# A change to a kernel

A Trainium2 kernel in raw Bass. Each change is traced through the code before it is run; then its result is given, and at the end why.

## The inputs

From the reference program:

~~~python
kernel_name = 'mk_decoder_preln_d1_seqx_r8_0b6122'
~~~

The reference program's inputs, by name, type and shape:

~~~text
x: float32 [4, 256, 128]
ctx_1024: float32 [4, 1601, 128]
L0_attn_P_q: float32 [16, 128, 64]
L0_attn_P_k: float32 [16, 128, 64]
L0_attn_P_v: float32 [16, 128, 64]
L0_attn_P_o: float32 [16, 128, 64]
L0_xattn_Wq: float32 [128, 1024]
L0_xattn_bq: float32 [1024]
L0_xattn_Wk: float32 [128, 1024]
L0_xattn_bk: float32 [1024]
L0_xattn_Wv: float32 [128, 1024]
L0_xattn_bv: float32 [1024]
L0_xattn_Wo: float32 [1024, 128]
L0_xattn_bo: float32 [128]
L0_xattn_ln_gamma: float32 [128]
L0_xattn_ln_beta: float32 [128]
L0_ffn_w_gate: int32 [384, 128]
L0_ffn_w_up: int32 [384, 128]
L0_ffn_w_down: int32 [128, 384]
~~~

## The kernel

This version passes the check below. Parts that the changes do not touch are left out, as marked.

~~~python
from contextlib import ExitStack
import concourse.bass as bass
from concourse import mybir
ALU = mybir.AluOpType
ACT = mybir.ActivationFunctionType
AX = mybir.AxisListType
F32 = mybir.dt.float32
F32R = mybir.dt.float32r
BF16 = mybir.dt.bfloat16
I32 = mybir.dt.int32
EPS = 1e-5
MASKED = -1e30
def decoder_layer(nc, x, ctx_t, pq_t, pk_t, pv, po, wq_t, wk_t, wq, wk, bq, bk, wv, bv, wo, bo, gamma, beta,
                  w_gate_t, w_up_t, w_down_t, out):
    B, SQ, D = x.shape
    SK = ctx_t.shape[2]
    DK, H = pq_t.shape[0] // 2, pq_t.shape[1] * 2
    HV = wv.shape[1]
    P = 128
    QT = SQ // P
    NP = H // 2
    NC = HV // P
    KT = -(-SK // P)
    KL = SK - (KT - 1) * P
    CH = 4
    CW = SK // CH
    CL = SK - (CH - 1) * CW
    SKP = SK + SK % 2
    HID = w_gate_t.shape[1]
    HT = HID // P
    TEMP = 1.0 / float(DK) ** 0.5
    SHARP = float(DK) ** 0.5
    NU = H * QT
    NJ = NP * QT
    TG = -(-KT // 4)
    N_REST = 10
    NV = KT * 2
    with ExitStack() as ctx:
        def sb(name, shape, dt=F32):
            return ctx.enter_context(nc.sbuf_tensor(name, shape, dt))
        def pb(name, shape):
            return ctx.enter_context(nc.psum_tensor(name, shape, F32))
        def sem(name):
            return ctx.enter_context(nc.semaphore(name))
        w_pv = sb("w_pv", [P, HV])
        w_po = sb("w_po", [P, NC, D])
        w_wo = sb("w_wo", [P, NC, D])
        wv_hi = sb("wv_hi", [P, HV], F32R)
        wv_lo = sb("wv_lo", [P, HV], F32R)
        qk_self = sb("qk_self", [P, H, D])
        qk_cross = sb("qk_cross", [P, H, D])
        qbias = sb("qbias", [P, H])
        ub = sb("ub", [P, H])
        t0 = sb("t0", [P, H])
        bv_c = sb("bv_c", [P, NC])
        bo_in = sb("bo_in", [P, D])
        bo_all = sb("bo_all", [P, D])
        gamma_all = sb("gamma_all", [P, D])
        beta_all = sb("beta_all", [P, D])
        gate_w = sb("gate_w", [P, HID])
        up_w = sb("up_w", [P, HID])
        down_w = sb("down_w", [P, HT, D])
        ident = sb("ident", [P, P])
        ident_b = sb("ident_b", [P, P], BF16)
        mask_b = sb("mask_b", [P, P], BF16)
        nhalf = sb("nhalf", [P, QT])
        x_in = sb("x_in", [P, QT, D])
        x1 = sb("x1", [P, QT, D])
        x2 = sb("x2", [P, QT, D])
        xn = [sb(f"xn{k}", [P, QT, D]) for k in range(3)]
        xt = [sb(f"xt{k}", [P, SQ]) for k in range(3)]
        spare = sb("spare", [P, 1])
        stats = sb("stats", [P, QT, 6])
        mv = sb("mv", [P, QT, 2])
        var = sb("var", [P, QT])
        rstd = sb("rstd", [P, QT])
        ctx_raw = sb("ctx_raw", [P, SKP])
        ctx_hi = sb("ctx_hi", [P, SKP], F32R)
        ctx_lo = sb("ctx_lo", [P, SKP], F32R)
        vals = sb("vals", [P, KT, HV])
        qs = sb("qs", [P, 2, 2 * SQ])
        es = sb("es", [P, 2, P + SQ])
        junk = sb("junk", [P, 2, QT, P])
        nmx = sb("nmx", [P, H, QT])
        nmx8 = sb("nmx8", [P, H, QT])
        sums_s = sb("sums_s", [P, QT, H])
        diag_s = sb("diag_s", [P, QT, H])
        rsum_s = sb("rsum_s", [P, QT, H])
        wdiag = sb("wdiag", [P, QT, H])
        o_self_t = sb("o_self_t", [P, NC, P])
        tterm = sb("tterm", [P, QT, H])
        tterm8 = sb("tterm8", [P, QT, H])
        q_hi = sb("q_hi", [P, 2, 2 * SQ], F32R)
        q_lo = sb("q_lo", [P, 2, 2 * SQ], F32R)
        mx4 = sb("mx4", [P, CH])
        mx3 = sb("mx3", [P, 1])
        nb = sb("nb", [P, 1])
        ebias = sb("ebias", [P, 2])
        probs = sb("probs", [P, 2, SK])
        sums = sb("sums", [P, 8, 3])
        sum1 = sb("sum1", [P, 2])
        rsum = sb("rsum", [P, 2])
        rwide = sb("rwide", [P, 2, DK])
        o_self = probs[:, :, 0:HV]
        probs_t = sb("probs_t", [P, 2, 2, KT, P])
        wide_wq, wide_wk, wide_bq, wide_bk = (
            probs_t[:, :, :, :, :].rearrange("p j a i q -> p (j a i q)")[:, i * HV:(i + 1) * HV] for i in range(4))
        rt = sb("rt", [P, P])
        attn_t = sb("attn_t", [P, NP, SQ])
        y = sb("y", [P, QT, D])
        h_e = sb("h_e", [P, HT, SQ])
        h_act = sb("h_act", [P, HT, SQ])
        fin = sb("fin", [P, QT, D])
        stage = vals[:, :, :].rearrange("p k v -> p (k v)")
        st_pq, st_pk, st_wq, st_wk = (
            stage[:, i * NP * D:(i + 1) * NP * D].rearrange("p (h d) -> p h d", h=NP) for i in range(4))
        w_wv = stage[:, 4 * H * D:4 * H * D + HV]
        ints = stage[:, 4 * H * D + HV:4 * H * D + HV + 3 * HID].bitcast(I32)
        gate_int, up_int = ints[:, 0:HID], ints[:, HID:2 * HID]
        down_int = ints[:, 2 * HID:3 * HID].rearrange("p (c d) -> p c d", c=HT)
        bv_wide = stage[:, 4 * H * D + HV + 3 * HID:4 * H * D + 2 * HV + 3 * HID].rearrange("p (c n) -> p c n", c=NC)
        ps_s = pb("ps_s", [P, CH, 512])
        ps_t = [pb("ps_t0", [P, 512]), pb("ps_t1", [P, 512])]
        ps_o = pb("ps_o", [P, 512])
        ps_m = pb("ps_m", [P, 512])
        ps_h = [ps_o, ps_m]
        w_self = sem("w_self")
        w_cross = sem("w_cross")
        w_bias = sem("w_bias")
        bias_mul = sem("bias_mul")
        w_in = sem("w_in")
        x_got = sem("x_got")
        ctx_got = sem("ctx_got")
        out_put = sem("out_put")
        consts = sem("consts")
        fold_mm = sem("fold_mm")
        bias_done = sem("bias_done")
        fold_cp = sem("fold_cp")
        prep = sem("prep")
        dve_step = sem("dve_step")
        wvhi_done = sem("wvhi_done")
        ctxhi_done = sem("ctxhi_done")
        ctxlo_done = sem("ctxlo_done")
        v_mm = sem("v_mm")
        v_cp = sem("v_cp")
        var_done = sem("var_done")
        rstd_done = sem("rstd_done")
        xn_done = [sem(f"xn_done{k}") for k in range(3)]
        xt_mm = [sem(f"xt_mm{k}") for k in range(3)]
        xt_cp = [sem(f"xt_cp{k}") for k in range(3)]
        qs_mm = sem("qs_mm")
        qs_cp = sem("qs_cp")
        logit_mm = sem("logit_mm")
        nmax_done = sem("nmax_done")
        es_done = sem("es_done")
        diag_done = sem("diag_done")
        vs_mm = sem("vs_mm")
        os_done = sem("os_done")
        ot_mm = sem("ot_mm")
        ot_cp = sem("ot_cp")
# ... lines 161 to 186 left out
        PRE_STEPS = 3
        FIRST_STEPS, SELF_STEPS, CROSS_STEPS, TAIL_STEPS = 2, 20, 129, 22
        NX = 3
        AV_CUT = (KT + 1) // 2
        V_HEAD = [0, 0] + [1] * (H - 2)
        V_OUT = (2, 1, 2, 3)
        V_ROWS, V_SCORES = 1, 1
        LAST_HIDDEN = 11
        assert sum(V_HEAD) + sum(V_OUT) + V_ROWS + V_SCORES + 2 == NV
        def batches(eng, self_part, cross_part, tail):
            self_part(0, False)
            with eng.Fori(1, B) as b:
                cross_part(b - 1, b)
                self_part(b, True)
            cross_part(B - 1, None)
            tail(B - 1)
        def v_bank(k):
            return ps_s[:, 2 + k % 2, :] if k < NV - 2 else (ps_o, ps_m)[k - (NV - 2)][:, :]
        @block.sync
        def _(sp):
            def load(s, dst, src):
                sp.dma_start(dst, src).then_inc(s, 16)
            def load_x(b):
                sp.dma_start(x_in[:, :, :], x[b].rearrange("(t p) d -> p t d", p=P)).then_inc(x_got, 16)
            def load_ctx(b):
                sp.dma_start(ctx_raw[:, 0:SK], ctx_t[b]).then_inc(ctx_got, 16)
            load_x(0)
            load(w_self, st_pq, pq_t)
            load(w_self, st_pk, pk_t)
            load(w_cross, st_wq, wq_t)
            load(w_cross, st_wk, wk_t)
            load(w_cross, w_wv, wv)
            load_ctx(0)
            rest = [
                (w_pv[:, :], pv), (w_po[:, :, :], po.rearrange("(c p) d -> p c d", p=P)),
                (w_wo[:, :, :], wo.rearrange("(c p) d -> p c d", p=P)),
                (bv_c[:, :], bv), (bo_in[:, :], bo.partition_broadcast(P)),
                (gamma_all[:, :], gamma.partition_broadcast(P)), (beta_all[:, :], beta.partition_broadcast(P)),
                (gate_int, w_gate_t), (up_int, w_up_t), (down_int, w_down_t.rearrange("(c p) d -> p c d", p=P)),
            ]
            assert len(rest) == N_REST
            for dst, src in rest:
                load(w_in, dst, src)
            for dst, src in ((wide_wq, wq), (wide_wk, wk), (wide_bq, bq.partition_broadcast(P)),
                             (wide_bk, bk.partition_broadcast(P))):
                load(w_bias, dst, src)
            with sp.Fori(1, B) as b:
                sp.wait_ge(x1_done, b)
                load_x(b)
                sp.wait_ge(ctxlo_done, b)
                load_ctx(b)
        @block.gpsimd
        def _(pool):
            pool.memset(ident[:, :], 0.0).then_inc(consts, 1)
            pool.memset(mask_b[:, :], 0.0).then_inc(consts, 1)
            pool.memset(nhalf[:, :], -0.5)
            pool.memset(ctx_raw[:, SK:SKP], 0.0)
            pool.wait_ge(consts, 2)
            pool.affine_select(out=ident[:, :], in_=ident[:, :], compare_op=ALU.not_equal, fill=1.0, base=0,
                               pattern=[[-1, P]], channel_multiplier=1).then_inc(consts, 1)
            pool.affine_select(out=mask_b[:, :], in_=mask_b[:, :], compare_op=ALU.is_ge, fill=MASKED, base=0,
                               pattern=[[-1, P]], channel_multiplier=1).then_inc(consts, 1)
            pool.wait_ge(consts, 4)
            pool.tensor_copy(ident_b[:, :], ident[:, :]).then_inc(consts, 1)
            pool.wait_ge(var_done, 1)
            pool.tensor_tensor(rstd[:, :], var[:, :], nhalf[:, :], ALU.pow).then_inc(rstd_done, 1)
            pool.wait_ge(w_bias, 64)
            pool.tensor_tensor(wide_wk, wide_wk, wide_bq, ALU.mult).then_inc(bias_mul, 1)
            pool.tensor_tensor(wide_wq, wide_wq, wide_bk, ALU.mult).then_inc(bias_mul, 1)
            pool.wait_ge(bias_mul, 2)
            pool.tensor_tensor(wide_bq, wide_bq, wide_bk, ALU.mult).then_inc(bias_mul, 1)
            with pool.Fori(1, 4 * B) as k:
                pool.wait_ge(var_done, k + 1)
                pool.tensor_tensor(rstd[:, :], var[:, :], nhalf[:, :], ALU.pow).then_inc(rstd_done, 1)
        @block.tensor
        def _(pe):
            pe.wait_ge(consts, 5)
            for g in range(4):
                pe.wait_ge(w_self if g < 2 else w_cross, 32 if g < 2 else 48)
                wa, wb = (st_pq, st_pk) if g < 2 else (st_wq, st_wk)
                if g >= 2:
                    pe.wait_ge(fold_cp, g - 1)
                for j in range(4):
                    for a in range(2):
                        rows, p = slice(a * DK, (a + 1) * DK), 4 * (g % 2) + j
                        mm = pe.matmul(ps_s[:, 2 * (g % 2) + a, j * D:(j + 1) * D], wa[rows, p, :], wb[rows, p, :],
                                       start=True, stop=True)
                mm.then_inc(fold_mm, 1)
            def fold_bias():
                pe.wait_ge(prep, 2)
                pe.wait_ge(w_in, 16 * N_REST)
                for c in range(NC):
                    mm = pe.matmul(ps_o[:, 0:D], bv_wide[:, c, :], w_wo[:, c, :], start=(c == 0), stop=(c == NC - 1))
                mm.then_inc(fold_mm, 1)
                pe.wait_ge(fold_cp, 4)
                pe.wait_ge(wvhi_done, 1)
            def transpose_rows(k, b):
                pe.wait_ge(xn_done[k], b + 1)
                for t in range(QT):
                    mm = pe.transpose(ps_m[:, t * P:(t + 1) * P], xn[k][:, t, :], ident[:, :])
                mm.then_inc(xt_mm[k], 1)
            def project_out(b):
                pe.wait_ge(attn_done, b * NJ + NJ)
                for t in range(QT):
                    for c in range(NP):
                        mm = pe.matmul(ps_o[:, t * P:(t + 1) * P], attn_t[:, c, t * P:(t + 1) * P], w_wo[:, c, :],
                                       start=(c == 0), stop=(c == NP - 1))
                mm.then_inc(y_mm, 1)
            def gate_up(b, c):
                bank = ps_h[c % 2]
                if c == 0:
                    pe.wait_ge(xt_cp[2], b + 1)
                if c >= 2:
                    pe.wait_ge(hact_done, b * HT + (c - 1))
                pe.matmul(bank[:, 0:SQ], gate_w[:, c * P:(c + 1) * P], xt[2][:, :], start=True, stop=True)
                pe.matmul(bank[:, SQ:2 * SQ], up_w[:, c * P:(c + 1) * P], xt[2][:, :], start=True,
                          stop=True).then_inc(ffn_mm, 1)
            def down(b):
                pe.wait_ge(hact_done, b * HT + HT)
                for t in range(QT):
                    for c in range(HT):
                        mm = pe.matmul(ps_o[:, t * P:(t + 1) * P], h_act[:, c, t * P:(t + 1) * P], down_w[:, c, :],
                                       start=(c == 0), stop=(c == HT - 1))
                mm.then_inc(down_mm, 1)
            def tail(b):
                project_out(b)
                transpose_rows(2, b)
                for c in range(HT):
                    gate_up(b, c)
                down(b)
            def values(b, first, n):
                for k in range(first, first + n):
                    i, half = k // 2, k % 2
                    rows = P if i < KT - 1 else KL
                    keys, cols = slice(i * P, i * P + rows), slice(half * 512, half * 512 + 512)
                    if k == 0:
                        pe.wait_ge(ctxhi_done, b + 1)
                        pe.wait_ge(ctxlo_done, b + 1)
                    if k >= 2:
                        pe.wait_ge(v_cp, b * NV + (k - 1))
                    if k == NV - 2:
                        pe.wait_ge(t_done, b + 1)
                    if k == NV - 1:
                        pe.wait_ge(qlo_done, b * NP + 1)
                    dst = v_bank(k)[0:rows, :]
                    pe.matmul(dst, ctx_hi[:, keys], wv_hi[:, cols], start=True, stop=False)
                    pe.matmul(dst, ctx_hi[:, keys], wv_lo[:, cols], start=False, stop=False)
                    pe.matmul(dst, ctx_lo[:, keys], wv_hi[:, cols], start=False, stop=True).then_inc(v_mm, 1)
            def self_q(b, p, follows):
                if p >= 2:
                    pe.wait_ge(qs_cp, b * NP + (p - 1))
                elif follows:
                    pe.wait_ge(pt_act if p == 0 else pt_dve, b * NU * 2)
                for a in range(2):
                    mm = pe.matmul(ps_t[p % 2][:, a * SQ:(a + 1) * SQ], qk_self[:, 2 * p + a, :], xt[0][:, :],
                                   start=True, stop=True)
                mm.then_inc(qs_mm, 1)
            def self_part(b, follows):
                if not follows:
                    transpose_rows(0, b)
                    pe.wait_ge(fold_cp, 2)
                    pe.wait_ge(xt_cp[0], b + 1)
                    self_q(b, 0, follows)
                    fold_bias()
                for h in range(H):
                    if h % 2 == 0 and h // 2 + 1 < NP:
                        self_q(b, h // 2 + 1, follows)
                    values(b, sum(V_HEAD[:h]), V_HEAD[h])
                    pe.wait_ge(qs_cp, b * NP + (h // 2 + 1))
                    if h >= 2:
                        pe.wait_ge(es_done, b * H + (h - 1))
                    q = qs[:, (h // 2) % 2, (h % 2) * SQ:(h % 2 + 1) * SQ]
                    bank = ps_s[:, h % 2, :]
                    pe.matmul(bank[:, 0:P], q[:, 0:P], xt[0][:, 0:P], start=True, stop=False)
                    pe.matmul(bank[:, 0:P], ident_b[:, :], mask_b[:, :], start=False, stop=True)
                    pe.matmul(bank[:, P:P + SQ], q[:, P:SQ], xt[0][:, :], start=True, stop=False)
                    pe.matmul(bank[:, 2 * P:3 * P], ident_b[:, :], mask_b[:, :], start=False,
                              stop=True).then_inc(logit_mm, 1)
                    if follows and h == 1:
                        project_out(b - 1)
# ... lines 367 to 373 left out
                def self_values(t):
# ... lines 375 to 378 left out
                    for n in range(2):
                        mm = pe.matmul(ps_t[n][:, :], xt[0][:, t * P:(t + 1) * P], w_pv[:, n * 512:(n + 1) * 512],
                                       start=True, stop=True)
                    mm.then_inc(vs_mm, 1)
                def turn_self(t):
                    pe.wait_ge(os_done, b * QT + (t + 1))
                    if t == 0:
                        pe.wait_ge(es_done, b * H + H)
                    for c in range(NC):
                        mm = pe.transpose(ps_s[:, c // 4, (c % 4) * P:(c % 4 + 1) * P],
                                          o_self[:, t, c * P:(c + 1) * P], ident[:, :])
                    mm.then_inc(ot_mm, 1)
                def project_self(t):
                    pe.wait_ge(ot_cp, b * QT + (t + 1))
                    if t == 0:
                        if follows:
                            pe.wait_ge(fin_done, b)
                        else:
                            pe.wait_ge(fold_cp, 5)
                    for c in range(NC):
                        mm = pe.matmul(ps_o[:, t * P:(t + 1) * P], o_self_t[:, c, :], w_po[:, c, :],
                                       start=(c == 0), stop=(c == NC - 1))
                    mm.then_inc(ys_mm, 1)
                self_values(0)
                values(b, sum(V_HEAD) + sum(V_OUT[:0]), V_OUT[0])
# ... lines 404 to 413 left out
            def cross_part(b, nxt):
                transpose_rows(1, b)
                values(b, NV - 2 - V_SCORES - V_ROWS, V_ROWS)
                pe.wait_ge(xt_cp[1], b + 1)
                pe.wait_ge(bias_done, 1)
                for t in range(QT):
                    mm = pe.matmul(ps_o[:, t * H:(t + 1) * H], xt[1][:, t * P:(t + 1) * P], ub[:, :],
                                   start=True, stop=True)
                mm.then_inc(t_mm, 1)
                def cross_q(p):
                    for a in range(2):
                        mm = pe.matmul(ps_m[:, a * SQ:(a + 1) * SQ], qk_cross[:, 2 * p + a, :], xt[1][:, :],
                                       start=True, stop=True)
                    mm.then_inc(q_mm, 1)
                def scores(u):
                    p, t, a = u // 4, u // 2 % 2, u % 2
                    at = a * SQ + t * P
                    hi, lo = q_hi[:, p % 2, at:at + P], q_lo[:, p % 2, at:at + P]
                    pe.wait_ge(qhi_done, b * NP + (p + 1))
                    pe.wait_ge(qlo_done, b * NP + (p + 1))
                    if u == 0:
                        pe.wait_ge(v_cp, b * NV + NV - 2)
                    for c in range(CH):
                        if u > 0 and c != 1:
                            pe.wait_ge(exp_done, b * NU * NX + (NX * (u - 1) + max(c, 1)))
                        n = CW if c < CH - 1 else SKP - (CH - 1) * CW
                        keys, dst = slice(c * CW, c * CW + n), ps_s[:, c, 0:n]
                        pe.matmul(dst, hi, ctx_hi[:, keys], start=True, stop=False)
                        pe.matmul(dst, hi, ctx_lo[:, keys], start=False, stop=False)
                        pe.matmul(dst, lo, ctx_hi[:, keys], start=False, stop=True).then_inc(s_mm, 1)
                def transposes(u, groups):
                    for g in groups:
# ... lines 446 to 449 left out
                        for i in range(4 * g, min(4 * g + 4, KT)):
                            n = P if i < KT - 1 else KL
                            mm = pe.transpose(ps_t[g % 2][0:n, (i % 4) * P:(i % 4 + 1) * P],
                                              probs[:, u % 2, i * P:i * P + n], ident[:, :])
                        mm.then_inc(pt_mm, 1)
                def weigh(j, part):
                    p = j // QT
                    if part == 0:
                        pe.wait_ge(pt_act, b * NU * 2 + (4 * j + 3))
                        pe.wait_ge(pt_dve, b * NU * 2 + (4 * j + 3))
                        if j == 0:
                            pe.wait_ge(t_done, b + 1)
                        else:
                            pe.wait_ge(attn_done, b * NJ + j)
                    else:
                        pe.wait_ge(pt_act, b * NU * 2 + 4 * (j + 1))
                        pe.wait_ge(pt_dve, b * NU * 2 + 4 * (j + 1))
                    for i in range(0, AV_CUT) if part == 0 else range(AV_CUT, KT):
                        rows = P if i < KT - 1 else KL
                        for a in range(2):
                            at = (2 * p + a) * DK
                            mm = pe.matmul(ps_o[a * DK:(a + 1) * DK, 0:P], vals[0:rows, i, at:at + DK],
                                           probs_t[0:rows, j % 2, a, i, :], start=(i == 0), stop=(i == KT - 1),
                                           skip_group_check=True)
                    if part == 1:
                        mm.then_inc(av_mm, 1)
                def turn_weights(j):
                    pe.wait_ge(rwide_done, b * NJ + (j + 1))
                    if j > 0:
                        pe.wait_ge(rt_cp, b * NJ + j)
                    pe.wait_ge(qlo_done, b * NP + min((2 * j + 2) // 4 + 1, NP))
                    pe.transpose(ps_m[:, 0:P], rwide[:, :, :].rearrange("p a k -> p (a k)"),
                                 ident[:, :]).then_inc(rt_mm, 1)
                cross_q(0)
                values(b, NV - 2 - V_SCORES, V_SCORES)
                scores(0)
                values(b, NV - 2, 2)
                for u in range(NU):
                    if u + 1 < NU:
                        scores(u + 1)
                    if u == 0:
                        pe.wait_ge(v_cp, b * NV + NV)
                    if u == NU - 1:
# ... lines 493 to 500 left out
                    if u % 4 == 1 and u // 4 + 1 < NP:
                        if u > 4:
                            pe.wait_ge(rt_cp, b * NJ + (u // 2))
                        cross_q(u // 4 + 1)
                if nxt is not None:
                    pe.wait_ge(rt_cp, b * NJ + (NJ - 1))
                    transpose_rows(0, nxt)
                weigh(NJ - 1, 0)
                if nxt is not None:
                    pe.wait_ge(xt_cp[0], nxt + 1)
                    self_q(nxt, 0, True)
                turn_weights(NJ - 1)
                weigh(NJ - 1, 1)
            batches(pe, self_part, cross_part, tail)
        @block.scalar
        def _(act):
            act.wait_ge(w_cross, 48)
            act.activation(wv_hi[:, :], w_wv, ACT.Copy).then_inc(wvhi_done, 1)
            def copy_rows(k, b):
                act.wait_ge(xt_mm[k], b + 1)
                act.activation(xt[k][:, :], ps_m[:, 0:SQ], ACT.Copy).then_inc(xt_cp[k], 1)
            def gate_exp(b, c):
                act.wait_ge(ffn_mm, b * HT + (c + 1))
                act.activation(h_e[:, c, :], ps_h[c % 2][:, 0:SQ], ACT.Exp, scale=-1.0).then_inc(sig_done, 1)
            def store(b):
                act.wait_ge(fin_done, b + 1)
                act.dma_start(out[b].rearrange("(t p) d -> p t d", p=P), fin[:, :, :]).then_inc(out_put, 16)
            def tail(b):
                copy_rows(2, b)
                for c in range(HT):
                    gate_exp(b, c)
                store(b)
                act.wait_ge(out_put, 16 * (b + 1))
            def values(b, first, n):
                for k in range(first, first + n):
                    rows = P if k // 2 < KT - 1 else KL
                    act.wait_ge(v_mm, b * NV + (k + 1))
                    act.activation(vals[0:rows, k // 2, (k % 2) * 512:(k % 2 + 1) * 512],
                                   v_bank(k)[0:rows, :], ACT.Copy).then_inc(v_cp, 1)
            def self_q(b, p):
                act.wait_ge(qs_mm, b * NP + (p + 1))
                if p >= 2:
                    act.wait_ge(logit_mm, b * H + 2 * (p - 1))
                act.activation(qs[:, p % 2, :], ps_t[p % 2][:, :], ACT.Copy).then_inc(qs_cp, 1)
            def split_ctx(b, follows):
                act.wait_ge(ctx_got, b * 16 + 16)
                if follows:
                    act.wait_ge(s_mm, b * NU * CH)
                act.activation(ctx_hi[:, :], ctx_raw[:, :], ACT.Copy).then_inc(ctxhi_done, 1)
            def self_part(b, follows):
                if not follows:
                    act.wait_ge(consts, 5)
                    split_ctx(b, follows)
                    copy_rows(0, b)
                    self_q(b, 0)
                for h in range(H):
                    if h % 2 == 0 and h // 2 + 1 < NP:
                        self_q(b, h // 2 + 1)
                    values(b, sum(V_HEAD[:h]), V_HEAD[h])
                    act.wait_ge(nmax_done, b * H + (h + 1))
                    if h >= 2:
                        act.wait_ge(diag_done, b * H + (h - 1))
                    for t in range(QT):
                        lo, n = t * P, (t + 1) * P
                        ins = act.activation(es[:, h % 2, lo:lo + n], ps_s[:, h % 2, lo:lo + n], ACT.Exp,
                                             bias=nmx8[:, h, t:t + 1], scale=SHARP, accum_out=sums_s[:, t, h:h + 1])
                    ins.then_inc(es_done, 1)
                    if follows and h == 5:
                        copy_rows(2, b - 1)
                    if follows and h == 6:
                        gate_exp(b - 1, 0)
                        gate_exp(b - 1, 1)
                    if follows and h == LAST_HIDDEN:
                        gate_exp(b - 1, 2)
                def copy_self(t):
                    act.wait_ge(ot_mm, b * QT + (t + 1))
                    if t > 0:
                        act.wait_ge(ys_mm, b * QT + t)
                    act.activation(o_self_t[:, :, :], ps_s[:, 0:2, :].rearrange("p b (c n) -> p (b c) n", n=P),
                                   ACT.Copy).then_inc(ot_cp, 1)
                values(b, sum(V_HEAD) + sum(V_OUT[:0]), V_OUT[0])
                copy_self(0)
                values(b, sum(V_HEAD) + sum(V_OUT[:1]), V_OUT[1])
                copy_self(1)
                values(b, sum(V_HEAD) + sum(V_OUT[:2]), V_OUT[2])
                if follows:
                    store(b - 1)
                values(b, sum(V_HEAD) + sum(V_OUT[:3]), V_OUT[3])
                if follows:
                    act.wait_ge(out_put, b * 16)
            def cross_part(b, nxt):
                copy_rows(1, b)
                values(b, NV - 2 - V_SCORES - V_ROWS, V_ROWS)
                def cross_q_hi(p):
                    act.wait_ge(q_mm, b * NP + (p + 1))
                    for a in range(2):
                        ins = act.activation(q_hi[:, p % 2, a * SQ:(a + 1) * SQ], ps_m[:, a * SQ:(a + 1) * SQ],
                                             ACT.Identity, bias=qbias[:, 2 * p + a:2 * p + a + 1])
                    ins.then_inc(qhi_done, 1)
                def exps(u):
                    act.wait_ge(ebias_done, b * NU + (u + 1))
                    if u >= 2:
                        act.wait_ge(pt_mm, b * NU * TG + TG * (u - 1))
                    for k in range(NX):
                        c, n = (0, 2) if k == 0 else (k + 1, 1)
                        w = CW if c < CH - 1 else CL
                        act.activation(probs[:, u % 2, c * CW:c * CW + n * w].rearrange("p (c k) -> p c k", c=n),
                                       ps_s[:, c:c + n, 0:w], ACT.Exp, bias=ebias[:, u % 2:u % 2 + 1], scale=TEMP,
                                       accum_out=sums[:, u % 8, k:k + 1]).then_inc(exp_done, 1)
                def copy_group(u, g):
                    j, a = u // 2, u % 2
                    act.wait_ge(pt_mm, b * NU * TG + (TG * u + g + 1))
                    if g == 0 and j >= 2:
                        act.wait_ge(av_mm, b * NJ + (j - 1))
                    n = min(4, KT - 4 * g)
                    act.activation(probs_t[:, j % 2, a, 4 * g:4 * g + n, :],
                                   ps_t[0][:, 0:n * P].rearrange("p (i q) -> p i q", q=P),
                                   ACT.Copy).then_inc(pt_act, 1)
                def copy_weights(j):
                    act.wait_ge(rt_mm, b * NJ + (j + 1))
                    if j > 0:
                        act.wait_ge(attn_done, b * NJ + j)
                    act.activation(rt[:, :], ps_m[:, 0:P], ACT.Copy).then_inc(rt_cp, 1)
                cross_q_hi(0)
                values(b, NV - 2 - V_SCORES, V_SCORES)
                values(b, NV - 2, 2)
                exps(0)
                for u in range(NU):
                    copy_group(u, 0)
                    if u + 1 < NU:
                        exps(u + 1)
                    copy_group(u, 2)
                    if u % 2 == 0 and u > 0:
                        copy_weights(u // 2 - 1)
                    if u % 4 == 1 and u // 4 + 1 < NP:
                        cross_q_hi(u // 4 + 1)
                if nxt is not None:
                    copy_rows(0, nxt)
                    split_ctx(nxt, True)
                    self_q(nxt, 0)
                copy_weights(NJ - 1)
            batches(act, self_part, cross_part, tail)
        @block.vector
        def _(dve):
            steps, base = [0], [0]
            def then(ins):
                steps[0] += 1
                ins.then_inc(dve_step, 1)
                dve.wait_ge(dve_step, base[0] + steps[0])
            def moments(src):
# ... lines 651 to 657 left out
                dve.tensor_scalar(var[:, :], mv[:, :, 1], EPS, None, ALU.add).then_inc(var_done, 1)
            def scaled(k, src, dst):
                dve.wait_ge(rstd_done, k + 1)
                for t in range(QT):
                    ins = dve.tensor_scalar(dst[:, t, :], src[:, t, :], mv[:, t, 0:1], rstd[:, t:t + 1],
                                            ALU.subtract, ALU.mult)
                return ins
            def normalise(k, src, dst):
                moments(src)
                return scaled(k, src, dst)
            dve.wait_ge(x_got, 16)
            normalise(0, x_in, xn[0]).then_inc(xn_done[0], 1)
            folded = 0
            for weights in (qk_self, qk_cross):
                if weights is qk_cross:
                    dve.wait_ge(wvhi_done, 1)
                    dve.tensor_tensor(wv_lo[:, :], w_wv, wv_hi[:, :].bitcast(F32), ALU.subtract).then_inc(prep, 1)
                for g in range(2):
                    folded += 1
                    dve.wait_ge(fold_mm, folded)
                    dve.tensor_copy(weights[:, 8 * g:8 * g + 8, :].rearrange("p (j a) d -> p a j d", a=2),
                                    ps_s[:, 2 * g:2 * g + 2, :].rearrange("p a (j d) -> p a j d", d=D)).then_inc(fold_cp, 1)
            dve.wait_ge(w_in, 16 * N_REST)
            dve.tensor_copy(bv_wide, bv_c[:, :].unsqueeze(2).broadcast_to([P, NC, P])).then_inc(prep, 1)
            dve.tensor_scalar(gate_w[:, :], gate_int, 1.0 / 127.0, None, ALU.mult)
            dve.tensor_scalar(up_w[:, :], up_int, 1.0 / 127.0, None, ALU.mult)
            then(dve.tensor_scalar(down_w[:, :, :], down_int, 1.0 / 127.0, None, ALU.mult))
            dve.wait_ge(fold_mm, 5)
            dve.tensor_tensor(bo_all[:, :], ps_o[:, 0:D], bo_in[:, :], ALU.add).then_inc(fold_cp, 1)
            assert steps[0] == PRE_STEPS
            steps[0], base[0] = 0, PRE_STEPS
            def both(row):
                return row[:, :].unsqueeze(1).broadcast_to([P, QT, D])
            def tail_rows(b, k, parts=(0, 1, 2)):
                if 0 in parts:
                    dve.wait_ge(y_mm, b + 1)
                    then(dve.tensor_tensor(y[:, :, :], ps_o[:, 0:SQ].rearrange("p (t d) -> p t d", d=D), both(bo_all),
                                           ALU.add))
                    then(dve.tensor_tensor(y[:, :, :], y[:, :, :], xn[1][:, :, :], ALU.add))
# ... lines 697 to 705 left out
            def tail_hidden(b, c, parts=(0, 1, 2)):
                if 0 in parts:
                    dve.wait_ge(sig_done, b * HT + (c + 1))
                    then(dve.tensor_scalar(h_e[:, c, :], h_e[:, c, :], 1.0, None, ALU.add))
                    then(dve.reciprocal(h_e[:, c, 0:P], h_e[:, c, 0:P]))
                if 1 in parts:
                    then(dve.reciprocal(h_e[:, c, P:SQ], h_e[:, c, P:SQ]))
                if 2 in parts:
                    bank = ps_h[c % 2]
                    then(dve.tensor_tensor(h_e[:, c, :], bank[:, 0:SQ], h_e[:, c, :], ALU.mult))
                    dve.tensor_tensor(h_act[:, c, :], bank[:, SQ:2 * SQ], h_e[:, c, :],
                                      ALU.mult).then_inc(hact_done, 1)
            def tail_out(b):
                dve.wait_ge(down_mm, b + 1)
                dve.tensor_tensor(fin[:, :, :], ps_o[:, 0:SQ].rearrange("p (t d) -> p t d", d=D), x2[:, :, :],
                                  ALU.add).then_inc(fin_done, 1)
            def tail(b):
                tail_rows(b, 4 * b + 2)
                for c in range(HT):
                    tail_hidden(b, c)
                dve.wait_ge(out_put, b * 16)
                tail_out(b)
            def ctx_rest(b):
                dve.wait_ge(ctxhi_done, b + 1)
                dve.tensor_tensor(ctx_lo[:, :], ctx_raw[:, :], ctx_hi[:, :].bitcast(F32),
                                  ALU.subtract).then_inc(ctxlo_done, 1)
            def self_part(b, follows):
                if not follows:
                    ctx_rest(b)
                def diagonal(h):
                    dve.wait_ge(es_done, b * H + (h + 1))
                    for t in range(QT):
                        ins = dve.scalar_tensor_tensor(out=junk[:, h % 2, t, :],
                                                       in0=es[:, h % 2, 2 * t * P:(2 * t + 1) * P],
                                                       scalar=1.0, in1=ident[:, :], op0=ALU.mult, op1=ALU.mult,
                                                       accum_out=diag_s[:, t, h:h + 1])
                    ins.then_inc(diag_done, 1)
                for h in range(H):
                    if follows and 2 <= h < 5:
                        tail_rows(b - 1, 4 * b - 1, (h - 2,))
                    dve.wait_ge(logit_mm, b * H + (h + 1))
                    for t in range(QT):
                        lo, n = t * P, (t + 1) * P
                        ins = dve.tensor_reduce(nmx[:, h, t:t + 1], ps_s[:, h % 2, lo:lo + n], AX.X, ALU.max,
                                                negate=True)
                    then(ins)
                    dve.tensor_scalar(nmx8[:, h, :], nmx[:, h, :], SHARP, None, ALU.mult).then_inc(nmax_done, 1)
                    if h > 0:
                        diagonal(h - 1)
                    if follows and 7 <= h < 7 + 3 * HT:
                        tail_hidden(b - 1, (h - 7) // 3, ((h - 7) % 3,))
                diagonal(H - 1)
                then(dve.reciprocal(rsum_s[:, :, :], sums_s[:, :, :]))
                dve.wait_ge(diag_done, b * H + H)
                then(dve.tensor_tensor(wdiag[:, :, :], diag_s[:, :, :], rsum_s[:, :, :], ALU.mult))
                for t in range(QT):
                    dve.wait_ge(vs_mm, b * QT + (t + 1))
                    for n in range(2):
                        w = wdiag[:, t, 8 * n:8 * n + 8].unsqueeze(2).broadcast_to([P, 8, DK])
                        ins = dve.tensor_tensor(o_self[:, t, n * 512:(n + 1) * 512].rearrange("p (h k) -> p h k", k=DK),
                                                ps_t[n][:, :].rearrange("p (h k) -> p h k", k=DK), w, ALU.mult)
                    ins.then_inc(os_done, 1)
                    if follows and t == 0:
                        tail_out(b - 1)
                    if not follows and t == 0:
                        for k, (dst, src) in enumerate(((qbias, wide_wk), (ub, wide_wq), (t0, wide_bq))):
                            dve.wait_ge(bias_mul, k + 1)
                            ins = dve.tensor_reduce(dst[:, :], src.rearrange("p (h k) -> p h k", k=DK), AX.X, ALU.add)
                        ins.then_inc(bias_done, 1)
                dve.wait_ge(ys_mm, b * QT + QT)
                ins = dve.tensor_tensor(x1[:, :, :], ps_o[:, 0:SQ].rearrange("p (t d) -> p t d", d=D), x_in[:, :, :],
                                        ALU.add)
                ins.then_inc(x1_done, 1)
                dve.wait_ge(x1_done, b + 1)
                normalise(4 * b + 1, x1, xn[1]).then_inc(xn_done[1], 1)
                assert steps[0] == (SELF_STEPS if not follows else CROSS_STEPS + FIRST_STEPS + TAIL_STEPS + SELF_STEPS)
            def cross_part(b, nxt):
                steps[0] = 0
                base[0] = b * (CROSS_STEPS + FIRST_STEPS + TAIL_STEPS + SELF_STEPS) + (PRE_STEPS + SELF_STEPS)
                dve.wait_ge(t_mm, b + 1)
                for t in range(QT):
                    ins = dve.tensor_tensor(tterm[:, t, :], ps_o[:, t * H:(t + 1) * H], t0[:, :], ALU.add)
                then(ins)
                dve.tensor_scalar(tterm8[:, :, :], tterm[:, :, :], TEMP, None, ALU.mult).then_inc(t_done, 1)
                dve.wait_ge(t_done, b + 1)
                def cross_q_lo(p):
                    dve.wait_ge(qhi_done, b * NP + (p + 1))
                    for a in range(2):
                        cols = slice(a * SQ, (a + 1) * SQ)
                        ins = dve.scalar_tensor_tensor(out=q_lo[:, p % 2, cols], in0=ps_m[:, cols],
                                                       scalar=qbias[:, 2 * p + a:2 * p + a + 1],
                                                       in1=q_hi[:, p % 2, cols].bitcast(F32),
                                                       op0=ALU.add, op1=ALU.subtract)
                    ins.then_inc(qlo_done, 1)
                def maxima(u):
# ... lines 801 to 815 left out
                def copy_group(u, g):
# ... lines 817 to 822 left out
                    dve.tensor_copy(probs_t[0:rows, j % 2, a, 4 * g:4 * g + n, :],
                                    ps_t[1][0:rows, 0:n * P].rearrange("p (i q) -> p i q", q=P)).then_inc(pt_dve, 1)
                def weights_wide(j):
                    s0 = 2 * (j % 4)
# ... lines 827 to 832 left out
                def normal_out(j):
                    p, t = j // QT, j % QT
                    dve.wait_ge(rt_cp, b * NJ + (j + 1))
                    dve.wait_ge(av_mm, b * NJ + (j + 1))
                    dve.tensor_tensor(attn_t[:, p, t * P:(t + 1) * P], ps_o[:, 0:P], rt[:, :],
                                      ALU.mult).then_inc(attn_done, 1)
                cross_q_lo(0)
                maxima(0)
                for u in range(NU):
# ... lines 842 to 850 left out
                        weights_wide(u // 2)
                    if u % 4 == 1 and u // 4 + 1 < NP:
                        cross_q_lo(u // 4 + 1)
                    if nxt is not None and u == NU - 4:
                        dve.wait_ge(x_got, nxt * 16 + 16)
                        moments(x_in)
                    if nxt is not None and u == NU - 3:
                        scaled(4 * nxt - 2, x_in, xn[0]).then_inc(xn_done[0], 1)
                if nxt is not None:
                    ctx_rest(nxt)
                normal_out(NJ - 1)
                assert steps[0] == CROSS_STEPS + (FIRST_STEPS if nxt is not None else 0)
            batches(dve, self_part, cross_part, tail)
def kernel(**inputs):
    import numpy as np
    import concourse.bacc as bacc
    from concourse.bass_utils import run_bass_kernel_spmd
    a = {k: np.asarray(v) for k, v in inputs.items()}
    def pairs(w):
        h, k, d = w.shape
        return w.reshape(h // 2, 2, k, d).transpose(1, 2, 0, 3).reshape(2 * k, h // 2, d)
    def by_head(w):
        return w.reshape(w.shape[0], -1, 64).transpose(1, 2, 0)
# ... lines 874 to 898 left out
    for name, v in laid.items():
        v = np.ascontiguousarray(v)
        arrays[f"in_{name}"] = v
        args.append(nc.dram_tensor(f"in_{name}", v.shape, mybir.dt.from_np(v.dtype), kind="ExternalInput").ap())
    out = nc.dram_tensor("out_x", a["x"].shape, F32, kind="ExternalOutput").ap()
# ... lines 904 to 907 left out
~~~

## The check

Each version is built for the chip and then run in the instruction-level simulator with its race detector on. The run must end, and the outputs must be finite and agree with the reference within bounds. A version can fail by a data race, a semaphore race, a deadlock, NaN or inf, wrong values, a read of memory that it has not written, or a refusal by the build. The simulator fills memory that was never written with NaN and refuses most reads of bytes that still belong to an earlier tile. The race detector takes semaphore waits and drains, with what follows from them, as order. Queue order serves between TensorE's matmuls and transposes, except in the row-tile case below; on another engine it does not order a compute instruction's write after an earlier compute instruction's read, whatever the distance. It also counts as data races, when nothing orders them, two engines on one PSUM bank and 32-partition quadrant, reads included; two matmuls from different row tiles of one tiling mode into one bank and quadrant; and two Pool instructions in which different Q7 cores both read or both write the same 16 partitions, the cores being counted from each operand's start partition. A wait on an engine's compute instruction covers its earlier compute instructions. Most reads of SBUF or PSUM bytes last written under another tensor's name are refused, padding included.

## Change 1, to the kernel above

~~~diff
--- before.py
+++ after.py
@@ -47,8 +47,8 @@
         w_wo = sb("w_wo", [P, NC, D])
         wv_hi = sb("wv_hi", [P, HV], F32R)
         wv_lo = sb("wv_lo", [P, HV], F32R)
-        qk_self = sb("qk_self", [P, H, D])
-        qk_cross = sb("qk_cross", [P, H, D])
+        qk_self_hi, qk_self_lo = sb("qk_self_hi", [P, H, D], F32R), sb("qk_self_lo", [P, H, D], F32R)
+        qk_cross_hi, qk_cross_lo = sb("qk_cross_hi", [P, H, D], F32R), sb("qk_cross_lo", [P, H, D], F32R)
         qbias = sb("qbias", [P, H])
         ub = sb("ub", [P, H])
         t0 = sb("t0", [P, H])
@@ -69,6 +69,8 @@
         x2 = sb("x2", [P, QT, D])
         xn = [sb(f"xn{k}", [P, QT, D]) for k in range(3)]
         xt = [sb(f"xt{k}", [P, SQ]) for k in range(3)]
+        xt_hi = [sb(f"xt_hi{k}", [P, SQ], F32R) for k in range(2)]
+        xt_lo = [sb(f"xt_lo{k}", [P, SQ], F32R) for k in range(2)]
         spare = sb("spare", [P, 1])
         stats = sb("stats", [P, QT, 6])
         mv = sb("mv", [P, QT, 2])
@@ -78,16 +80,12 @@
         ctx_hi = sb("ctx_hi", [P, SKP], F32R)
         ctx_lo = sb("ctx_lo", [P, SKP], F32R)
         vals = sb("vals", [P, KT, HV])
-        qs = sb("qs", [P, 2, 2 * SQ])
-        es = sb("es", [P, 2, P + SQ])
-        junk = sb("junk", [P, 2, QT, P])
         nmx = sb("nmx", [P, H, QT])
         nmx8 = sb("nmx8", [P, H, QT])
         sums_s = sb("sums_s", [P, QT, H])
         diag_s = sb("diag_s", [P, QT, H])
         rsum_s = sb("rsum_s", [P, QT, H])
         wdiag = sb("wdiag", [P, QT, H])
-        o_self_t = sb("o_self_t", [P, NC, P])
         tterm = sb("tterm", [P, QT, H])
         tterm8 = sb("tterm8", [P, QT, H])
         q_hi = sb("q_hi", [P, 2, 2 * SQ], F32R)
@@ -97,19 +95,24 @@
         nb = sb("nb", [P, 1])
         ebias = sb("ebias", [P, 2])
         probs = sb("probs", [P, 2, SK])
+        probs_t = sb("probs_t", [P, 2, 2, KT, P])
         sums = sb("sums", [P, 8, 3])
         sum1 = sb("sum1", [P, 2])
         rsum = sb("rsum", [P, 2])
         rwide = sb("rwide", [P, 2, DK])
-        o_self = probs[:, :, 0:HV]
-        probs_t = sb("probs_t", [P, 2, 2, KT, P])
-        wide_wq, wide_wk, wide_bq, wide_bk = (
-            probs_t[:, :, :, :, :].rearrange("p j a i q -> p (j a i q)")[:, i * HV:(i + 1) * HV] for i in range(4))
         rt = sb("rt", [P, P])
         attn_t = sb("attn_t", [P, NP, SQ])
+        o_self = probs[:, :, 0:HV]
+        rooms = [probs_t[:, j, :, :, :].rearrange("p a i q -> p (a i q)") for j in range(2)]
+        qs = rooms[0][:, 0:4 * SQ].rearrange("p (s n) -> p s n", s=2)
+        es = rooms[0][:, 4 * SQ:4 * SQ + 2 * (P + SQ)].rearrange("p (s n) -> p s n", s=2)
+        junk = rooms[0][:, 7 * SQ:9 * SQ].rearrange("p (s t n) -> p s t n", s=2, t=QT)
+        o_self_t = rooms[0][:, 9 * SQ:9 * SQ + HV].rearrange("p (c n) -> p c n", c=NC)
+        h_e = rooms[1][:, 0:HT * SQ].rearrange("p (c n) -> p c n", c=HT)
+        h_act = rooms[1][:, HT * SQ:2 * HT * SQ].rearrange("p (c n) -> p c n", c=HT)
+        wide_wq, wide_wk, wide_bq = (rooms[1][:, i * HV:(i + 1) * HV] for i in range(3))
+        wide_bk = attn_t[:, :, :].rearrange("p c n -> p (c n)")[:, 0:HV]
         y = sb("y", [P, QT, D])
-        h_e = sb("h_e", [P, HT, SQ])
-        h_act = sb("h_act", [P, HT, SQ])
         fin = sb("fin", [P, QT, D])
         stage = vals[:, :, :].rearrange("p k v -> p (k v)")
         st_pq, st_pk, st_wq, st_wk = (
@@ -135,6 +138,7 @@
         consts = sem("consts")
         fold_mm = sem("fold_mm")
         bias_done = sem("bias_done")
+        fold_hi = sem("fold_hi")
         fold_cp = sem("fold_cp")
         prep = sem("prep")
         dve_step = sem("dve_step")
@@ -148,6 +152,8 @@
         xn_done = [sem(f"xn_done{k}") for k in range(3)]
         xt_mm = [sem(f"xt_mm{k}") for k in range(3)]
         xt_cp = [sem(f"xt_cp{k}") for k in range(3)]
+        xthi_done = [sem(f"xthi_done{k}") for k in range(2)]
+        xtlo_done = [sem(f"xtlo_done{k}") for k in range(2)]
         qs_mm = sem("qs_mm")
         qs_cp = sem("qs_cp")
         logit_mm = sem("logit_mm")
@@ -202,6 +208,10 @@
             tail(B - 1)
         def v_bank(k):
             return ps_s[:, 2 + k % 2, :] if k < NV - 2 else (ps_o, ps_m)[k - (NV - 2)][:, :]
+        def folded(weights, g):
+            return weights[:, 8 * (g % 2):8 * (g % 2) + 8, :].rearrange("p (j a) d -> p a j d", a=2)
+        def folded_bank(g):
+            return ps_s[:, 2 * (g % 2):2 * (g % 2) + 2, :].rearrange("p a (j d) -> p a j d", d=D)
         @block.sync
         def _(sp):
             def load(s, dst, src):
@@ -332,20 +342,26 @@
                     pe.matmul(dst, ctx_hi[:, keys], wv_hi[:, cols], start=True, stop=False)
                     pe.matmul(dst, ctx_hi[:, keys], wv_lo[:, cols], start=False, stop=False)
                     pe.matmul(dst, ctx_lo[:, keys], wv_hi[:, cols], start=False, stop=True).then_inc(v_mm, 1)
+            def split_product(dst, w_hi, w_lo, k):
+                pe.matmul(dst, w_hi, xt_hi[k][:, :], start=True, stop=False)
+                pe.matmul(dst, w_lo, xt_hi[k][:, :], start=False, stop=False)
+                return pe.matmul(dst, w_hi, xt_lo[k][:, :], start=False, stop=True)
             def self_q(b, p, follows):
                 if p >= 2:
                     pe.wait_ge(qs_cp, b * NP + (p - 1))
                 elif follows:
                     pe.wait_ge(pt_act if p == 0 else pt_dve, b * NU * 2)
                 for a in range(2):
-                    mm = pe.matmul(ps_t[p % 2][:, a * SQ:(a + 1) * SQ], qk_self[:, 2 * p + a, :], xt[0][:, :],
-                                   start=True, stop=True)
+                    mm = split_product(ps_t[p % 2][:, a * SQ:(a + 1) * SQ], qk_self_hi[:, 2 * p + a, :],
+                                       qk_self_lo[:, 2 * p + a, :], 0)
                 mm.then_inc(qs_mm, 1)
             def self_part(b, follows):
                 if not follows:
                     transpose_rows(0, b)
                     pe.wait_ge(fold_cp, 2)
                     pe.wait_ge(xt_cp[0], b + 1)
+                    pe.wait_ge(xthi_done[0], b + 1)
+                    pe.wait_ge(xtlo_done[0], b + 1)
                     self_q(b, 0, follows)
                     fold_bias()
                 for h in range(H):
@@ -422,8 +438,8 @@
                 mm.then_inc(t_mm, 1)
                 def cross_q(p):
                     for a in range(2):
-                        mm = pe.matmul(ps_m[:, a * SQ:(a + 1) * SQ], qk_cross[:, 2 * p + a, :], xt[1][:, :],
-                                       start=True, stop=True)
+                        mm = split_product(ps_m[:, a * SQ:(a + 1) * SQ], qk_cross_hi[:, 2 * p + a, :],
+                                           qk_cross_lo[:, 2 * p + a, :], 1)
                     mm.then_inc(q_mm, 1)
                 def scores(u):
                     p, t, a = u // 4, u // 2 % 2, u % 2
@@ -480,6 +496,8 @@
                     pe.wait_ge(qlo_done, b * NP + min((2 * j + 2) // 4 + 1, NP))
                     pe.transpose(ps_m[:, 0:P], rwide[:, :, :].rearrange("p a k -> p (a k)"),
                                  ident[:, :]).then_inc(rt_mm, 1)
+                pe.wait_ge(xthi_done[1], b + 1)
+                pe.wait_ge(xtlo_done[1], b + 1)
                 cross_q(0)
                 values(b, NV - 2 - V_SCORES, V_SCORES)
                 scores(0)
@@ -508,16 +526,25 @@
                 weigh(NJ - 1, 0)
                 if nxt is not None:
                     pe.wait_ge(xt_cp[0], nxt + 1)
+                    pe.wait_ge(xthi_done[0], nxt + 1)
+                    pe.wait_ge(xtlo_done[0], nxt + 1)
                     self_q(nxt, 0, True)
                 turn_weights(NJ - 1)
                 weigh(NJ - 1, 1)
             batches(pe, self_part, cross_part, tail)
         @block.scalar
         def _(act):
-            act.wait_ge(w_cross, 48)
-            act.activation(wv_hi[:, :], w_wv, ACT.Copy).then_inc(wvhi_done, 1)
+            for g in range(4):
+                if g == 2:
+                    act.wait_ge(w_cross, 48)
+                    act.activation(wv_hi[:, :], w_wv, ACT.Copy).then_inc(wvhi_done, 1)
+                act.wait_ge(fold_mm, g + 1)
+                act.activation(folded((qk_self_hi, qk_cross_hi)[g // 2], g), folded_bank(g),
+                               ACT.Copy).then_inc(fold_hi, 1)
             def copy_rows(k, b):
                 act.wait_ge(xt_mm[k], b + 1)
+                if k < 2:
+                    act.activation(xt_hi[k][:, :], ps_m[:, 0:SQ], ACT.Copy).then_inc(xthi_done[k], 1)
                 act.activation(xt[k][:, :], ps_m[:, 0:SQ], ACT.Copy).then_inc(xt_cp[k], 1)
             def gate_exp(b, c):
                 act.wait_ge(ffn_mm, b * HT + (c + 1))
@@ -665,23 +692,27 @@
             def normalise(k, src, dst):
                 moments(src)
                 return scaled(k, src, dst)
+            def rows_rest(k, b):
+                dve.wait_ge(xt_cp[k], b + 1)
+                dve.wait_ge(xthi_done[k], b + 1)
+                dve.tensor_tensor(xt_lo[k][:, :], xt[k][:, :], xt_hi[k][:, :].bitcast(F32),
+                                  ALU.subtract).then_inc(xtlo_done[k], 1)
             dve.wait_ge(x_got, 16)
             normalise(0, x_in, xn[0]).then_inc(xn_done[0], 1)
-            folded = 0
-            for weights in (qk_self, qk_cross):
-                if weights is qk_cross:
+            for g in range(4):
+                if g == 2:
                     dve.wait_ge(wvhi_done, 1)
                     dve.tensor_tensor(wv_lo[:, :], w_wv, wv_hi[:, :].bitcast(F32), ALU.subtract).then_inc(prep, 1)
-                for g in range(2):
-                    folded += 1
-                    dve.wait_ge(fold_mm, folded)
-                    dve.tensor_copy(weights[:, 8 * g:8 * g + 8, :].rearrange("p (j a) d -> p a j d", a=2),
-                                    ps_s[:, 2 * g:2 * g + 2, :].rearrange("p a (j d) -> p a j d", d=D)).then_inc(fold_cp, 1)
+                hi, lo = ((qk_self_hi, qk_self_lo), (qk_cross_hi, qk_cross_lo))[g // 2]
+                dve.wait_ge(fold_hi, g + 1)
+                dve.tensor_tensor(folded(lo, g), folded_bank(g), folded(hi, g).bitcast(F32),
+                                  ALU.subtract).then_inc(fold_cp, 1)
             dve.wait_ge(w_in, 16 * N_REST)
             dve.tensor_copy(bv_wide, bv_c[:, :].unsqueeze(2).broadcast_to([P, NC, P])).then_inc(prep, 1)
             dve.tensor_scalar(gate_w[:, :], gate_int, 1.0 / 127.0, None, ALU.mult)
             dve.tensor_scalar(up_w[:, :], up_int, 1.0 / 127.0, None, ALU.mult)
             then(dve.tensor_scalar(down_w[:, :, :], down_int, 1.0 / 127.0, None, ALU.mult))
+            rows_rest(0, 0)
             dve.wait_ge(fold_mm, 5)
             dve.tensor_tensor(bo_all[:, :], ps_o[:, 0:D], bo_in[:, :], ALU.add).then_inc(fold_cp, 1)
             assert steps[0] == PRE_STEPS
@@ -782,6 +813,7 @@
             def cross_part(b, nxt):
                 steps[0] = 0
                 base[0] = b * (CROSS_STEPS + FIRST_STEPS + TAIL_STEPS + SELF_STEPS) + (PRE_STEPS + SELF_STEPS)
+                rows_rest(1, b)
                 dve.wait_ge(t_mm, b + 1)
                 for t in range(QT):
                     ins = dve.tensor_tensor(tterm[:, t, :], ps_o[:, t * H:(t + 1) * H], t0[:, :], ALU.add)
@@ -857,6 +889,7 @@
                     if nxt is not None and u == NU - 3:
                         scaled(4 * nxt - 2, x_in, xn[0]).then_inc(xn_done[0], 1)
                 if nxt is not None:
+                    rows_rest(0, nxt)
                     ctx_rest(nxt)
                 normal_out(NJ - 1)
                 assert steps[0] == CROSS_STEPS + (FIRST_STEPS if nxt is not None else 0)
~~~

### Trace

1. Hunks in order.
 - qk_self and qk_cross become F32R hi/lo pairs. xt_hi and xt_lo are new for k = 0, 1.
 - qs, es, junk, o_self_t, h_e and h_act lose their own SBUF and become views of probs_t. wide_wq, wide_wk and wide_bq move to room 1, and wide_bk moves to attn_t.
 - Semaphores fold_hi, xthi_done[2] and xtlo_done[2] are new, with helpers `folded` and `folded_bank`.
 - PE: `split_product` in self_q and cross_q (ps_t, ps_m), with waits on xthi/xtlo.
 - ACT: the fold loop writes hi parts, and copy_rows writes xt_hi.
 - DVE: the fold loop writes lo parts, and rows_rest is called in the preamble, at the start of cross_part and at its end.

2. Sizes. The assert on NV gives 14 + 8 + 1 + 1 + 2 = 26, so KT = 13. Further, H = 16, DK = 64, HV = 1024, SQ = 256, QT = 2, NP = 8, NJ = 16, NU = 32, HT = 3. A room is 2*13*128 = 3328 floats. Room 0 holds qs 0..1024, es 1024..1792 (2*384), junk 1792..2304 and o_self_t 2304..3328, which ends exactly at the edge. Room 1 holds h_e 0..768 and h_act 768..1536, and the three wide rows reach 3072. wide_bk takes 1024 of attn_t's 2048 floats. Views do not overlap wrongly inside a room, and each keeps its parent's name.

3. Space. Removed: 4096 + 3072 + 2048 + 4096 + 3072 + 3072 = 19456 B. Added: 16384 + 4096 = 20480 B. The total grows by 1024 B. With SK at its most, 1664, the sum is:
 - projection weights and wv hi/lo 20480, qk 32768, bias rows 2272, FFN weights 4608, idents and mask 1024, nhalf 8;
 - x, xn and xt 9216, xt hi/lo 4096, small statistics 84, ctx 19968, vals 53248, self/tterm statistics 1024;
 - q hi/lo 8192, mx4 to ebias 32, probs 13312, probs_t 26624, sums to rwide 624, rt 512, attn_t 8192, y and fin 2048.
 
 This comes to 208332 B against about 208 KiB. Small alignment gaps fit in the roughly 4,500 B left.

4. Fold order. PE g=0 writes banks 0,1 and g=1 writes banks 2,3. ACT waits `fold_mm, g + 1`, reads, then increments fold_hi. DVE waits `fold_hi, g + 1`, reads the same bank and increments fold_cp. Could PE overwrite or collide? g=2 waits fold_cp 1 and g=3 waits fold_cp 2, each behind both readers. The self logits come after fold_bias, which waits fold_cp 4. ACT at g=2 needs only a DMA, and DVE at g=2 needs wvhi_done, which ACT posts before its g=2 fold. No cycle forms.

5. Operands. DVE has one PSUM input and one SBUF input, which respects the one-PSUM-input rule in the Trainium skill's PSUM page. The weight view has free dims a, j, d, three of them, matching the three 3-D patterns of tensor_tensor in the scalar-operand page. F32R matmul operands are all written as F32R by ACT or DVE. In split_product the first matmul starts and the third stops. The a=0 group is finished before a=1 clears the bits, so its data stays.

6. First rows. PE runs transpose_rows(0,0), then waits fold_cp 2, xt_cp 1, xthi 1, xtlo 1. ACT's copy_rows(0,0) follows the fold loop and split_ctx(0), fed by DMA. DVE's rows_rest(0,0) stands before `dve.wait_ge(fold_mm, 5)`, after the w_in work. fold_mm 5 comes from fold_bias, after self_q(0). Had rows_rest stood after that wait, PE and DVE would block; in the printed order they do not. prep 2 precedes it too.

7. Steady end of cross_part(b), middle trip. Does `rows_rest(0, nxt)` block DVE? It needs ACT's copy_rows(0,nxt), which needs PE's transpose_rows(0,nxt), which needs rt_cp 15 and xn_done[0]; the latter is posted at u = NU-3. ctx_rest(nxt) already needed ctxhi_done, which ACT posts after that same copy_rows. PE's self_q(nxt,0) needs xtlo_done, and DVE posts it before normal_out(15), the only one of its steps there that waits for the later turn_weights. weigh(15,0) needs attn_done 15, from normal_out(14); the printed out-of-loop call is only NJ-1, though the loop body is partly left out.

8. Rewrites of xt, xt_hi and xt_lo. ACT overwrites xt_hi[0] after xt_mm[0] = nxt+1. Its readers are PE's self_q, earlier on PE, and DVE's rows_rest(0,b), whose xtlo_done PE waited for. DVE overwrites xt_lo[0] after xt_cp, behind the same PE work. k=1 has its waits before cross_q(0), and rows_rest(1,b) needs ACT's copy_rows(1,b), which needs transpose_rows(1,b). ps_m is read by ACT twice; the xt_cp waits cover both reads before PE reuses the bank.

9. qs against probs_t. ACT's self_q(nxt,0) writes room 0, floats 0..512, while weigh(15,1) may still read probs_t. Is it the same room? j=15 reads j%2 = 1, so the rooms differ. weigh(14) read room 0; weigh(15,0) waits attn_done 15, hence av_mm 15, before PE issues self_q, and ACT waits qs_mm. ACT's and DVE's older copies into room 0 are ordered through PE's pt_act and pt_dve waits. es, junk and o_self_t are written later, behind logit_mm, es_done or ot_mm.

10. The reverse direction. copy_group(0,0) on ACT writes room 0 over qs, behind pt_mm, after all PE reads of qs and o_self_t. DVE's reads of es end before os_done, which PE waited for in turn_self. junk's DVE writes are waited with `diag_done, b * H + H`. DVE's own copy_group wait is in left-out lines, but it needs the pt_mm result in ps_t[1].

11. h_e and h_act in room 1. gate_exp(b-1,0) waits ffn_mm, whose matmul follows weigh(15,1) on PE; the final tail is alike. DVE's first h_e write waits sig_done and h_act follows it. When room 1 is refilled at j=1, ACT waits pt_mm, behind down(b-1), which waited hact_done 3 and thus DVE's last h_e reads. The down call itself is in left-out lines, but tail_out inside self_part needs its down_mm.

12. Wide rows. For batch 0 no h_e exists. The DVE reductions end in bias_done, which PE waits before t_mm, so before any room-1 copy. wide_bk is last read by the third Pool multiply, and `bias_mul` 3 is waited by DVE before normal_out(0) writes attn_t. DMA targets are disjoint from room 0, where qs is written early.

13. Accuracy. hi·hi + lo·hi + hi·lo drops only lo·lo, the form the context scores already use; the factor-8 sharpening of self logits leaves a modest risk. rows_rest adds no `then`, so the step asserts hold.

14. Weighing. No fault was met. The riskiest new access is ACT's write of qs slot 0 into room 0 near the end of cross_part; it is closed by ACT's wait on self_q's qs_mm, which PE posts after weigh(14)'s matmuls and its pt_act and pt_dve waits. The forecast is a pass, with residual risk in left-out lines and in the tight space.

Verdict before the run: it passes the check (chance of passing: 85 in 100).

### Result

The version passed the check.

## Why change 1 passed

A near version deadlocked:

~~~text
DeadlockException: Deadlock detected!
simulate(): machine quiescent with 29 timeline(s) still parked — deadlock:
  core 0 I-122: parked on SemWait { wait: SyncWait { sync_type: semaphore, id: 120, ant_name: Some("var_done"), wait_mode: sem_ge_reg, wait_value: None, wait_reg: Some("Pool_tmp_119") }, receive_overhead_ns: 35 }
  core 0 I-173: parked on SemWait { wait: SyncWait { sync_type: semaphore, id: 133, ant_name: Some("xtlo_done0"), wait_mode: sem_ge_imm, wait_value: Some(1), wait_reg: None }, receive_overhead_ns: 29 }
[cut]
~~~

From that version to this one:

~~~diff
--- before.py
+++ after.py
@@ -693,4 +693,9 @@
                 moments(src)
                 return scaled(k, src, dst)
+            def rows_rest(k, b):
+                dve.wait_ge(xt_cp[k], b + 1)
+                dve.wait_ge(xthi_done[k], b + 1)
+                dve.tensor_tensor(xt_lo[k][:, :], xt[k][:, :], xt_hi[k][:, :].bitcast(F32),
+                                  ALU.subtract).then_inc(xtlo_done[k], 1)
             dve.wait_ge(x_got, 16)
             normalise(0, x_in, xn[0]).then_inc(xn_done[0], 1)
@@ -708,4 +713,5 @@
             dve.tensor_scalar(up_w[:, :], up_int, 1.0 / 127.0, None, ALU.mult)
             then(dve.tensor_scalar(down_w[:, :, :], down_int, 1.0 / 127.0, None, ALU.mult))
+            rows_rest(0, 0)
             dve.wait_ge(fold_mm, 5)
             dve.tensor_tensor(bo_all[:, :], ps_o[:, 0:D], bo_in[:, :], ALU.add).then_inc(fold_cp, 1)
@@ -751,9 +757,4 @@
                 dve.wait_ge(out_put, b * 16)
                 tail_out(b)
-            def rows_rest(k, b):
-                dve.wait_ge(xt_cp[k], b + 1)
-                dve.wait_ge(xthi_done[k], b + 1)
-                dve.tensor_tensor(xt_lo[k][:, :], xt[k][:, :], xt_hi[k][:, :].bitcast(F32),
-                                  ALU.subtract).then_inc(xtlo_done[k], 1)
             def ctx_rest(b):
                 dve.wait_ge(ctxhi_done, b + 1)
@@ -762,5 +763,4 @@
             def self_part(b, follows):
                 if not follows:
-                    rows_rest(0, b)
                     ctx_rest(b)
                 def diagonal(h):
~~~

The easiest place to break is the first batch. PE now waits `pe.wait_ge(xtlo_done[0], b + 1)` before `self_q(b, 0, follows)`, and `fold_bias()` comes after it. `fold_bias` makes the fifth `fold_mm` increment, on which DVE waits at `dve.wait_ge(fold_mm, 5)`. The line that keeps this right is `rows_rest(0, 0)`, printed just before that DVE wait. It needs only `xt_cp[0]` and `xthi_done[0]`, which ACT posts after the four folds, the context split and PE's first transpose, none of which needs `fold_bias`.

The near version called `rows_rest(0, b)` in `self_part`, behind the wait for `fold_mm` 5. DVE then waited for `fold_bias`, and PE waited for the `xtlo_done[0]` that DVE had yet to post. The message shows I-173 parked on `xtlo_done0` at value 1, which matches PE's first wait. The Pool wait on `var_done` is likely a consequence, since the next variance comes later on DVE. DVE's own parked wait is not in the printed part, so that half follows from the code. The deciding rule also comes from the code: an engine's queue must not wait for a result that depends on its own later instruction.

The shared rooms hold by similar ordering: from the second batch on, `qs` enters room 0 only after ACT has waited for `qs_mm`, which PE posts after the matmuls of `weigh(NJ - 2, 1)`.

On a chip. No chip run of this version is shown, and a pass in the simulator leaves that open.

The trace in hindsight. Step 6 decided it: it traced the first batch and named the exact block that the near version met. Step 4 is false where it says "ACT at g=2 needs only a DMA": that pass also runs `act.wait_ge(fold_mm, g + 1)`, so value 3, which PE posts after `fold_cp` reaches 1; still no cycle forms. The space sum recounts to 208332 B, about 4,500 B under the limit of about 208 KiB, and the growth to 1024 B. Steps 7, 10 and 11 rested partly on left-out lines. The pass settles for the simulator the doubts on accuracy, space and those lines.

To carry over. When a change makes one engine wait for a value that a second engine must now produce in the preamble, check that the second engine's producing instruction stands before any wait on work that the first engine does after its new wait.
